# A change to a kernel

A Trainium2 kernel in raw Bass. Each change is traced through the code before it is run; then its result is given, and at the end why.

## The inputs

From the reference program:

~~~python
kernel_name = 'mk_seq_postln_d1_jaxref_r8_f9eae1'
_drawn_inputs = setup_inputs
def setup_inputs(seed: int=0):
    np.random.seed(seed)
    _w = jnp.asarray
    def _L0_attn_setup():
        import jax, jax.numpy as jnp
        import numpy as np
        import math
        B, S, HID = (2, 500, 128)
        H, W, STRIDE = (16, 64, 32)
        D = HID // H
        key = jax.random.key(seed)
        ks = jax.random.split(key, 10)
        std = 0.02
        inp = {'hidden_states': jax.random.normal(ks[0], (B, S, HID), dtype=jnp.float32), 'Wq': jax.random.normal(ks[1], (HID, HID), dtype=jnp.float32) * std, 'bq': jnp.zeros((HID,), dtype=jnp.float32), 'Wk': jax.random.normal(ks[2], (HID, HID), dtype=jnp.float32) * std, 'bk': jnp.zeros((HID,), dtype=jnp.float32), 'Wv': jax.random.normal(ks[3], (HID, HID), dtype=jnp.float32) * std, 'bv': jnp.zeros((HID,), dtype=jnp.float32), 'Wo': jax.random.normal(ks[4], (HID, HID), dtype=jnp.float32) * std, 'bo': jnp.zeros((HID,), dtype=jnp.float32), 'pos_bias': jax.random.normal(ks[5], (H, W, W), dtype=jnp.float32) * std}
        return inp
    _L0_attn_in = _L0_attn_setup()
    def _L0_ffn_setup():
        import jax, jax.numpy as jnp
        import numpy as np
        TOP_K = 2
        key = jax.random.key(seed)
        k0, k1, k2, k3, k4 = jax.random.split(key, 5)
        B, S, D, H, E = (4, 256, 128, 256, 8)
        x = jax.random.normal(k0, (B, S, D), dtype=jnp.float32)
        router_w = jax.random.normal(k1, (E, D), dtype=jnp.float32) * D ** (-0.5)
        w_gate = jax.random.normal(k2, (E, D, H), dtype=jnp.float32) * D ** (-0.5)
        w_up = jax.random.normal(k3, (E, D, H), dtype=jnp.float32) * D ** (-0.5)
        w_down = jax.random.normal(k4, (E, H, D), dtype=jnp.float32) * H ** (-0.5)
        return {'x': x, 'router_w': router_w, 'w_gate': w_gate, 'w_up': w_up, 'w_down': w_down}
    _L0_ffn_in = _L0_ffn_setup()
    _d = {'L0_attn_hidden_states': _L0_attn_in['hidden_states'], 'L0_attn_Wq': _L0_attn_in['Wq'], 'L0_attn_bq': _L0_attn_in['bq'], 'L0_attn_Wk': _L0_attn_in['Wk'], 'L0_attn_bk': _L0_attn_in['bk'], 'L0_attn_Wv': _L0_attn_in['Wv'], 'L0_attn_bv': _L0_attn_in['bv'], 'L0_attn_Wo': _L0_attn_in['Wo'], 'L0_attn_bo': _L0_attn_in['bo'], 'L0_attn_pos_bias': _L0_attn_in['pos_bias'], 'L0_ffn_router_w': _L0_ffn_in['router_w'], 'L0_ffn_w_gate': _L0_ffn_in['w_gate'], 'L0_ffn_w_up': _L0_ffn_in['w_up'], 'L0_ffn_w_down': _L0_ffn_in['w_down']}
    _x0 = _d['L0_attn_hidden_states']
    _d['L0_attn_hidden_states'] = jax.random.normal(jax.random.fold_in(jax.random.key(seed), 1), (32, 256, 128), dtype=_x0.dtype)
    del _x0
    return _d
def setup_inputs(seed=0):
    import zlib
    import numpy as np
    out = dict(_drawn_inputs(seed))
    spreads = {'L0_attn_bq': (0.0, 0.8),
     'L0_attn_bk': (0.0, 2.0),
     'L0_attn_bv': (0.0, 0.1),
     'L0_attn_bo': (0.0, 0.1)}
    factors = {'L0_attn_Wq': 7.716, 'L0_attn_Wk': 7.525, 'L0_attn_pos_bias': 26.638}
    for name, (base, spread) in spreads.items():
        noise = np.random.default_rng([zlib.crc32(name.encode()), seed]).standard_normal(out[name].shape)
        drawn = base * np.exp(spread * noise) if base else spread * noise
        out[name] = jnp.asarray(drawn.astype(out[name].dtype))
    for name, factor in factors.items():
        out[name] = (out[name] * factor).astype(out[name].dtype)
    return out
~~~

## The kernel

This version passes the check below. Parts that the changes do not touch are left out, as marked.

~~~python
from contextlib import ExitStack
import math
import concourse.bass as bass
from concourse import mybir
F32 = mybir.dt.float32
F32R = mybir.dt.float32r
F16 = mybir.dt.float16
BF16 = mybir.dt.bfloat16
U32 = mybir.dt.uint32
I32 = mybir.dt.int32
ALU = mybir.AluOpType
ACT = mybir.ActivationFunctionType
AX_X = mybir.AxisListType.X
P = 128
B, S, DM = 32, 256, 128
H, W, STRIDE = 16, 64, 32
D = DM // H
E, HID = 8, 256
# ... lines 19 to 21 left out
SCALE = 1.0 / float(D) ** 0.5
STEPS = B // 2
TOK = 2 * S
# ... lines 25 to 46 left out
G = 4
C = 4
BY_POOL = (3, 5, 7, 9, 11, 13)
ROUNDS = [(0,), (1,)] + [(n, n + 1) for n in range(2, CHUNKS - 2, 2)] + [(CHUNKS - 2,), (CHUNKS - 1,)]
DEEP = 8
def round_of(k):
    return [n for n, ks in enumerate(ROUNDS) if k in ks][0]
UNITS = [(0, 64), (128, 192), (256, 320), (384, 448), (32, 96), (160, 416), (288, 352)]
NU = len(UNITS)
# ... lines 56 to 62 left out
def build(nc, x, wq, bq, wk, bk, wv, bv, wo, bo, bias, bias_t, rw_t, wg, wu, wd, out):
    scratch = nc.dram_tensor("scratch", (2, 2, 4, C, D * G, TOK), F16, kind="Internal").ap()
# ... lines 65 to 69 left out
    with ExitStack() as ctx:
        def sb(name, shape, dt=F32):
            return ctx.enter_context(nc.sbuf_tensor(name, shape, dt))
        def sem(name):
            return ctx.enter_context(nc.semaphore(name))
# ... lines 75 to 91 left out
        b_q, b_k, b_v, b_qs = (sb(n, [P, 1]) for n in ("b_q", "b_k", "b_v", "b_qs"))
        b_o = sb("b_o", [P, P])
        bias_hl = sb("bias_hl", [P, 2, 1024], F16)
        wgu_sb = sb("wgu_sb", [P, E, 2, 2 * HID])
        wd_sb = sb("wd_sb", [P, E, 2, P])
# ... lines 97 to 104 left out
        def sb(name, shape, dt=F32):
            return attention.enter_context(nc.sbuf_tensor(name, shape, dt))
# ... lines 107 to 109 left out
        qk_f = sb("qk_f", [P, 2, TOK])
        qk_hl = sb("qk_hl", [P, 2, 2, TOK], F16)
        v_sb = sb("v_sb", [P, 2, NU, H, 2, D + 1])
        neg_max = sb("neg_max", [P, 2, 2, NU, H // 2])
        maxt_sb = sb("maxt_sb", [NU * H, P], BF16)
        max_rows = sb("max_rows", [P, NU * H // 2, 64], BF16)
        prob = sb("prob", [P, 2, 1024])
# ... lines 117 to 141 left out
        def reuse(tile, taken_up, *shape):
            n = math.prod(shape)
            part = tile[:, taken_up[0]:taken_up[0] + n]
            taken_up[0] += n
            return part.rearrange("p (a b) -> p a b", b=shape[1]) if len(shape) == 2 else part
        products_in = ExitStack()
        blocks = products_in.enter_context(nc.sbuf_tensor("blocks", [P, 2, 2, G, 4, TOK], F16))
        stack = products_in.enter_context(nc.sbuf_tensor("stack", [P, 2, 2, G, TOK], F16))
        final_y = blocks[:, :, :, :, :, :].rearrange("p m n g j t -> p (m n g j t)").bitcast(F32).rearrange(
            "p (n t c d) -> p n t c d", t=TT, c=TOP, d=DM)
        products_in.close()
        w_slot = sb("w_slot", [P, WBUF, 2, 2 * HID], F32R)
# ... lines 154 to 161 left out
        qk_free = qk_f[:, :, :].rearrange("p n t -> p (n t)")
        hl_free = qk_hl[:, :, :, :].rearrange("p n h t -> p (n h t)").bitcast(F32)
# ... lines 164 to 176 left out
        qk_in, bqk_in, consts_in = sem("qk_in"), sem("bqk_in"), sem("consts_in")
        ident_made, v_cleared = sem("ident_made"), sem("v_cleared")
        bias_in = sem("bias_in")
# ... lines 180 to 187 left out
        qk_ps, qk_copied = sem("qk_ps"), sem("qk_copied")
        v_ps, v_copied = sem("v_ps"), sem("v_copied")
        halves = sem("halves")
# ... lines 191 to 195 left out
        cleared = sem("cleared")
        rows_cleared = sem("rows_cleared")
        s_ready, max_done = sem("s_ready"), sem("max_done")
        maxt_ps, maxt_ready, rows_in = sem("maxt_ps"), sem("maxt_ready"), sem("rows_in")
        st_ready, exp_done, pv_done = sem("st_ready"), sem("exp_done"), sem("pv_done")
# ... lines 201 to 205 left out
        w_in, rw_in = sem("w_in"), sem("rw_in")
# ... lines 207 to 219 left out
        N_QK, N_CONST = 2, 4
        LINKS = 16
        def after(eng, semaphore, count):
            if not isinstance(count, int) or count > 0:
                eng.wait_ge(semaphore, count)
        def settle(eng):
            eng.nop(nofuse=True)
        def there(k):
            return not isinstance(k, int) or k < STEPS
        def all_steps(eng, step):
            for i in range(STEPS):
                step(i, i % 2, i == 0, i == STEPS - 1)
        def scratch_free(eng, k):
            after(eng, s_stacked, 80 * (k - 1))
            settle(eng)
            after(eng, t_stacked, 80 * (k - 1))
            settle(eng)
        def store_half(eng, k, par, n, copies=range(C)):
            eng.wait_ge(halves, 4 * k + 2 * n + 2)
            eng.nop(nofuse=True)
            for c in copies:
                part = c % 2 if n == 0 else c // 2
                eng.dma_start(scratch[par, n, :, c, :, :].rearrange("j r t -> r j t"),
                              qk_hl[:, n, part, :]).then_inc(scratched, 16)
# ... lines 244 to 249 stand in the diff
            nc.gpsimd.wait_ge(rows_made, k + 1)
            settle(nc.gpsimd)
        def scatter(k, n):
            nc.gpsimd.indirect_dma_start(slots, bass.IndirectOffsetOnAxis(ap=slot_at[:, k % 2, n:n + 1], axis=0),
                                         rows_sb[:, k % 2, n // TT, n % TT, :], None).then_inc(scattered[k % 2], 16)
        def ranks_ps(k):
            return bank[1 if there(k + 2) else 0][:, HALF:2 * HALF]
        def residual_ps(k):
            if there(k + 1):
                return [(quarter_ps[:, :, 0:WIDE], 0, TT)]
            return [(bank[0][:, 0:3 * WIDE].rearrange("p (t c) -> p t c", c=WIDE), 0, 3),
                    (o_ps[:, HALF:HALF + WIDE].unsqueeze(1), 3, TT)]
        def table_value(eng, table, s, largest):
            return eng.value_load(table[0:1, s:s + 1], min_val=0, max_val=largest)
# ... lines 264 to 268 left out
        def sb(name, shape, dt=F32):
            return ctx.enter_context(nc.sbuf_tensor(name, shape, dt))
# ... lines 271 to 274 left out
        y_sb = sb("y_sb", [P, 4, TT, DM])
        with nc.Block() as block:
            @block.sync
            def _(sp):
                def load(k):
                    after(sp, xt_ps, k + 1 - XDEEP)
                    settle(sp)
                    after(sp, xb_ready, k + 1 - XDEEP)
                    settle(sp)
                    sp.dma_start(x_sb[:, k % XDEEP, :, :], x_steps[k]).then_inc(x_in[k % XDEEP], 16)
                load(0)
                for n, src in enumerate((wq, wk)):
                    sp.dma_start(qk_f[:, n, 0:P], src).then_inc(qk_in, 16)
# ... lines 288 to 302 stand in the diff
                    store_half(sp, k, par, 1)
                def landed(k):
                    sp.wait_ge(scratched, 16 * 2 * C * (k + 1))
                    settle(sp)
                def stacks(k, par, n, signal, js=range(4)):
# ... lines 308 to 314 stand in the diff
                    for j in js:
                        block_in(sp, par, n, j, signal)
                def stacks_s(k, par):
                    after(sp, s_ready, NU * (k - 1))
                    settle(sp)
                    stacks(k, par, 0, s_stacked)
                def stacks_t(k, par):
# ... lines 322 to 338 stand in the diff
                    if there(i + 1):
                        stacks_t(i + 1, 1 - par)
                    if there(i + 2):
                        halves_out(i + 2, par)
                    if there(i + 2):
# ... lines 344 to 351 stand in the diff
                stacks_t(0, 0)
                load(2)
# ... lines 354 to 362 stand in the diff
                    settle(sp)
                    for n in range(SPARE):
                        at = E * REGION + n * HALF
                        sp.dma_start(slots[at:at + HALF, :].rearrange("(p t) c -> p t c", p=P),
                                     fill[:, n, :, :]).then_inc(filled, 16)
                def expert_fills():
                    sp.wait_ge(fill_made, 3)
                    sp.wait_ge(tables_begun, 1)
                    settle(sp)
                    for e in range(E):
                        at = sp.value_load(fill_at[0:1, e:e + 1], min_val=REGION * e, max_val=REGION * e + N_TOK)
                        sp.dma_start(slots[bass.ds(at, HALF), :].rearrange("(p t) c -> p t c", p=P),
                                     fill[:, e, :, :]).then_inc(filled, 16)
# ... lines 376 to 381 left out
                sp.wait_ge(st_ready, NU * (STEPS - 1))
# ... lines 383 to 405 left out
            def _(pool):
# ... lines 407 to 417 left out
                    link(pool.affine_select(out=fold_f[:, :], in_=fold_f[:, :], compare_op=ALU.not_equal, fill=1.0,
                                            base=base, pattern=[[-1, P]], channel_multiplier=1))
                link(pool.tensor_copy(fold[:, :], fold_f[:, :]))
                windows = half[:, :].rearrange("p (a q) -> p a q", a=2)
                link(pool.memset(half[:, :], 0.0))
                link(pool.affine_select(out=windows, in_=windows, compare_op=ALU.not_equal, fill=1.0, base=0,
                                        pattern=[[-1, 2], [0, 64]], channel_multiplier=1))
                pool.affine_select(out=windows, in_=windows, compare_op=ALU.not_equal, fill=1.0, base=-64,
                                   pattern=[[-1, 2], [0, 64]], channel_multiplier=1).then_inc(first_constants, 1)
                pool.wait_ge(first_constants, 1)
                def add_bias(k, par):
                    pool.wait_ge(x_in[k % XDEEP], 16 * (k // XDEEP + 1))
                    after(pool, res_done, k - 1)
# ... lines 431 to 439 stand in the diff
                        pool.wait_ge(halves, 4 * k + 2 * n + 1)
                        pool.tensor_tensor(qk_hl[:, n, 1, :], qk_f[:, n, :], qk_hl[:, n, 0, :], ALU.subtract).then_inc(halves, 1)
                def deviation(k):
                    pool.wait_ge(mv_done, k + 1)
                    settle(pool)
                    pool.tensor_scalar(ve[:, :], mean_var[:, :, 1], EPS, None, ALU.add).then_inc(ve_done, 1)
                    pool.wait_ge(ve_done, k + 1)
                    after(pool, x1_done, k)
                    settle(pool)
                    pool.tensor_tensor(rstd[:, :], ve[:, :], minus_half[:, :], ALU.pow).then_inc(rstd_done, 1)
                def powers(k):
                    pool.wait_ge(neg_done, k + 1)
                    settle(pool)
                    pool.tensor_tensor(expo[:, :], euler[:, :], neg_top[:, :], ALU.pow).then_inc(expo_done, 1)
                def table_constants():
                    pool.wait_ge(halves, 4 * STEPS)
# ... lines 456 to 464 left out
                def make_fill():
                    pool.wait_ge(st_ready, NU * (STEPS - 1))
# ... lines 467 to 480 left out
                def step(i, par, first, last):
                    if i >= 3:
                        pool.wait_ge(st_ready, NU * i + 1)
                        settle(pool)
                        scatter(i - 3, NU)
                    if there(i + 2):
                        split(i + 2)
# ... lines 488 to 492 left out
                    if there(i + 1):
                        add_bias(i + 1, 1 - par)
# ... lines 495 to 511 left out
                        for n in range(TT, TOP * TT):
                            scatter(i - 2, n)
                        make_fill()
                        routed(i - 1)
                        for n in range(TOP * TT):
                            scatter(i - 1, n)
                    elif i >= 2:
                        for u in range(4, NU):
                            behind(i, u)
                            scatter(i - 2, u)
                link(pool.memset(v_sb[:, :, :, :, :, :], 0.0))
                for a in range(2):
                    for par in range(2):
# ... lines 525 to 533 stand in the diff
                               allow_small_or_imprecise_dtypes=True))
                link(pool.memset(ones[:, :], 1.0))
                link(pool.affine_select(out=tri[:, :], in_=ones[:, :], compare_op=ALU.is_gt, fill=0.0, base=0,
                                        pattern=[[1, P]], channel_multiplier=-1))
                for par in range(2):
# ... lines 539 to 544 stand in the diff
                for n, shares in enumerate(SHARES):
                    for q in range(4):
                        link(pool.tensor_scalar(diag[32 * q:32 * q + 32, q // 2, n, :], fold_f[32 * q:32 * q + 32, 0:64],
                                                shares[q % 2], None, ALU.mult))
                pool.memset(member[:, :, :], 0.0).then_inc(constants, 1)
                pool.wait_ge(constants, 1)
                all_steps(pool, step)
                for s in range(SLOT_CHUNKS):
                    results_out(s)
                    if s == 0:
                        deviation(STEPS - 1)
                    if s == 4:
                        powers(STEPS - 1)
# ... lines 558 to 567 left out
                def powers2(r, ks):
                    n, at = len(ks), slice(ks[0] % DEEP, ks[0] % DEEP + len(ks))
# ... lines 570 to 578 left out
                pool.wait_ge(halves_made, 1)
                for r, ks in enumerate(ROUNDS):
                    for k in ROUNDS[r + 1] if r + 1 < len(ROUNDS) else ():
                        if k in BY_POOL:
                            choices(k)
                    powers2(r, ks)
            @block.scalar
            def _(act):
                act.wait_ge(qk_in, 16 * N_QK)
                for n, w in enumerate((w_q, w_k)):
                    act.copy(w[:, :].rearrange("p (r j) -> p r j", j=4),
                             qk_f[:, n, 0:P].rearrange("p (j r) -> p r j", j=4)).then_inc(w_turned, 1)
                def xt_copy(k, par):
# ... lines 592 to 599 stand in the diff
                def values_of(par, units, quarter, a, src, tiles, rows=32):
                    dst = slice(32 * quarter, 32 * quarter + rows)
                    return act.copy(v_sb[dst, par, units, :, a, 0:D],
                                    quarter_ps[32 * src:32 * src + rows, tiles, 0:P].rearrange("p t (h d) -> p t h d", d=D))
                def v_copy(k, par, part):
                    if part == 0:
                        act.wait_ge(v_ps, k + 1)
                        after(act, pv_done, NU * (k - 1))
                        act.copy(x_logit[:, k % 2, :, :], quarter_ps[:, :, DM:WIDE])
                        for a in range(2):
                            values_of(par, slice(0, TT), 2 * a, a, 2 * a, slice(0, TT), 64)
                    elif part == 1:
                        for quarter in range(2):
                            values_of(par, slice(TT, NU), quarter, 0, quarter + 1, slice(0, 3))
                    else:
                        values_of(par, slice(4, 7, 2), 2, 1, 3, slice(0, 3, 2))
                        values_of(par, slice(4, 7, 2), 3, 1, 0, slice(1, 4, 2))
                        values_of(par, slice(5, 6), 2, 1, 1, slice(3, 4))
                        values_of(par, slice(5, 6), 3, 1, 2, slice(3, 4)).then_inc(v_copied, 1)
# ... lines 619 to 622 left out
                def norm(k, ts):
# ... lines 624 to 627 left out
                    for t in ts:
                        last = act.activation(rows_sb[:, k % 2, 0, t, 0:DM], res[:, t, :], ACT.Identity,
                                              bias=shift1[:, t:t + 1], scale=rstd[:, t:t + 1])
                    if ts[-1] == TT - 1:
                        last.then_inc(x1_done, 1)
                def ctx_copy(k):
                    act.wait_ge(ctx_done, NU * (k + 1))
                    after(act, wo_ps, k)
                    act.activation(ctxt_sb[:, :], ctx_ps[:, :], ACT.Identity, bias=b_v[:, :], scale=1.0).then_inc(ctxt_ready, 1)
                def step(i, par, first, last):
                    if not first:
                        ctx_copy(i - 1)
                    for u in range(NU):
                        act.wait_ge(st_ready, NU * i + u + 1)
                        after(act, pv_done, NU * i + u - 1)
                        act.activation(prob[:, (par + u) % 2, :], turned_scores(i, u)[:, :, :].rearrange("p b c -> p (b c)"),
                                       ACT.Exp).then_inc(exp_done, 1)
                        if u == 0 and first:
                            xt_copy(2, 0)
                        if u == (1 if first else 0) and there(i + 2):
                            qk_copy(i + 2)
                        if 2 <= u < 5 and there(i + 1):
                            v_copy(i + 1, 1 - par, u - 2)
# ... lines 651 to 658 left out
                    if there(i + 3):
                        xt_copy(i + 3, 1 - par)
                def weights_high(e):
                    if e == 0:
                        act.wait_ge(w_in, 48)
                    act.copy(wgu_sb[:, e, 0, :].bitcast(F32R), wgu_sb[:, e, 1, :]).then_inc(w_high, 1)
                def expert_of(s):
                    return table_value(act, expert_at, s, E - 1)
                def weights_in(s, e):
                    after(act, up_ps, s + 1 - WBUF)
                    settle(act)
                    act.copy(w_slot[:, s % WBUF, :, :], wgu_sb[:, e, :, :]).then_inc(w_ready, 1)
                def high(s):
                    act.wait_ge(xt2_ps, s + 1)
                    after(act, up_ps, s + 1 - HBUF)
                    settle(act)
                    act.copy(x_hi[:, s % HBUF, :], turned_ps(s)).then_inc(x_high, 1)
                def silu(s):
                    act.wait_ge(gate_ps, s + 1)
                    after(act, h_done, s - 1)
                    act.activation(silu_sb[:, s % 2, :], (score_ps, scoret_ps)[s % 2][:, 0, :], ACT.Silu).then_inc(silu_done, 1)
                xt_copy(0, 0)
                act.wait_ge(bqk_in, 32)
# ... lines 682 to 702 stand in the diff
                ctx_copy(STEPS - 1)
                high(1)
                weights_in(1, expert_of(1))
                for s in range(SLOT_CHUNKS):
                    if s + 2 < SLOT_CHUNKS:
                        if s + 2 == FIRST:
                            act.wait_ge(tables, 2)
                        e = expert_of(s + 2)
                    silu(s)
                    if s + 2 < SLOT_CHUNKS:
                        high(s + 2)
                        weights_in(s + 2, e)
                    if s in (5, 6):
                        norm(STEPS - 1, (0, 1) if s == 5 else (2, 3))
                for n in range(RBUF):
                    act.wait_ge(result_out[n], 16 * HT * len(range(n, SLOT_CHUNKS, RBUF)))
                    settle(act)
                for k in range(AHEAD):
                    act.dma_start(final_y[:, k, :, :, :].rearrange("p t c d -> p (t c d)"),
                                 results_steps[k]).then_inc(final_in[k], 16)
                for k in range(CHUNKS):
                    act.wait_ge(shift2_done, round_of(k) + 1)
                    after(act, y_out[k % 4], 16 * (k // 4))
                    for t in range(TT if k < CHUNKS - 1 else 2):
                        last = act.activation(y_sb[:, k % 4, t, :], total_sb[:, k % DEEP, t, :], ACT.Identity,
                                              bias=shift2[:, k % DEEP, t:t + 1], scale=rstd2[:, k % DEEP, t:t + 1])
# ... lines 729 to 744 stand in the diff
                dve.tensor_tensor(bias_hl[64:128, 1, :], prob[64:128, 1, :], bias_hl[64:128, 1, :],
                                  ALU.subtract).then_inc(dve_made, 1)
                dve.memset(ctxt_sb[:, 2 * P:3 * P], 1.0).then_inc(sums_made, 1)
                dve.wait_ge(sums_made, 1)
                dve.wait_ge(rw_in, 32)
# ... lines 750 to 756 stand in the diff
                                      AX_X, ALU.max, negate=True).then_inc(max_done, 1)
                def max_copy(k):
                    dve.wait_ge(maxt_ps, k + 1)
                    after(dve, rows_in, 32 * k)
                    dve.tensor_copy(maxt_sb[:, :], bank[0][0:NU * H, 0:P]).then_inc(maxt_ready, 1)
                def normalise(i, par, u):
                    n = NU * i + u
                    dve.wait_ge(pv_done, n + 1)
                    o = o_ps[:, 0:144].rearrange("p (h a d) -> p h a d", h=8, a=2)
                    dve.reciprocal(recip[:, :, :], o[:, :, :, D]).then_inc(recip_done, 1)
                    dve.wait_ge(recip_done, n + 1)
                    after(dve, ctx_done, n - 1)
                    dve.tensor_tensor(o_sb[:, (par + u) % 2, :, :, :].rearrange("p a h d -> p h a d"), o[:, :, :, 0:D],
# ... lines 770 to 802 left out
                def top_a(k):
# ... lines 804 to 810 left out
                    link(dve.tensor_tensor(logit[:, :, :], sum_logit[:, :, :], mean_logit[:, :, :], ALU.subtract), k, 2)
# ... lines 812 to 906 left out
                def weights_low(e):
                    dve.wait_ge(w_high, e + 1)
                    settle(dve)
                    dve.tensor_tensor(wgu_sb[:, e, 1, :], wgu_sb[:, e, 1, :], wgu_sb[:, e, 0, :],
                                      ALU.subtract).then_inc(w_low, 1)
# ... lines 912 to 916 left out
                def count_known(par):
# ... lines 918 to 921 left out
                    tied(dve.tensor_tensor(taken, counts[:, par, :], region, ALU.subtract))
# ... lines 923 to 937 left out
                def count_rest(par):
                    dve.tensor_copy(fill_at[:, :], counts[:, par, :]).then_inc(tables_begun, 1)
                    tied(dve.scalar_tensor_tensor(out=taken, in0=counts[:, par, :], scalar=float(HALF - 1), in1=region,
                                                  op0=ALU.add, op1=ALU.subtract))
# ... lines 942 to 947 left out
                def count_done():
                    tied(dve.tensor_tensor(ahead, full, cum, ALU.subtract))
# ... lines 950 to 952 left out
                def count_left():
                    tied(dve.tensor_reduce(rem, over, AX_X, ALU.add))
                    tied(dve.tensor_tensor(rem, rem, first_of[:, 0:E], ALU.subtract))
                    tied(dve.tensor_tensor(rise, first_of[:, 0:E], first_of[:, 1:E + 1], ALU.subtract))
# ... lines 957 to 982 left out
                def low(s):
# ... lines 984 to 986 left out
                    dve.tensor_tensor(x_lo[:, s % HBUF, :], turned_ps(s), x_hi[:, s % HBUF, :].bitcast(F32),
                                      ALU.subtract).then_inc(x_low, 1)
# ... lines 989 to 992 left out
                    dve.tensor_tensor(h_sb[:, s % HBUF, :, :].rearrange("p c t -> p (c t)"), silu_sb[:, s % 2, :],
                                      (score_ps, scoret_ps)[s % 2][:, 1, :], ALU.mult).then_inc(h_done, 1)
                def scale(s):
                    dve.wait_ge(y_ps, s + 1)
                    after(dve, result_out[s % RBUF], 16 * HT * (s // RBUF))
                    settle(dve)
                    y = (o_ps, ctx_ps)[s % 2]
                    dve.tensor_copy(result_at[s % RBUF][:, :], xin[:, s % XBUF, :, DM + 1])
                    for t in range(HT):
                        last = dve.scalar_tensor_tensor(out=scaled_sb[:, s % RBUF, t, :], in0=y[:, t * P:(t + 1) * P],
                                                        scalar=xin[:, s % XBUF, t, DM:DM + 1], in1=xin[:, s % XBUF, t, 0:DM],
                                                        op0=ALU.mult, op1=ALU.add)
                    last.then_inc(scaled, 1)
# ... lines 1006 to 1011 stand in the diff
                for s in range(SLOT_CHUNKS):
                    if s >= LATE:
                        scale(s - LATE)
                    hidden(s)
                    if s + 2 < SLOT_CHUNKS:
                        low(s + 2)
                    if s == 0:
                        residual(STEPS - 1, 1)
                        deviations(STEPS - 1)
                    if s == 4:
                        shift_x1(STEPS - 1)
                    if s == 8:
                        second_rows(STEPS - 1)
# ... lines 1025 to 1058 left out
                def shift(r, ks):
                    at = slice(ks[0] % DEEP, ks[0] % DEEP + len(ks))
# ... lines 1061 to 1067 left out
                for r, ks in enumerate(ROUNDS):
# ... lines 1069 to 1090 left out
                for t in range(2, TT):
                    last = dve.tensor_scalar(y_sb[:, k % 4, t, :], total_sb[:, k % DEEP, t, :], mv2[:, k % DEEP, t, 0:1],
                                             rstd2[:, k % DEEP, t:t + 1], ALU.subtract, ALU.mult)
                last.then_inc(last_rows, 1)
            @block.tensor
            def _(pe):
                pe.wait_ge(ident_made, 1)
                def turn_x(k, par):
                    pe.wait_ge(x_in[k % XDEEP], 16 * (k // XDEEP + 1))
                    if k == 1:
                        pe.wait_ge(qk_copied, 2)
                    elif k >= 2:
# ... lines 1103 to 1107 left out
                def project_qk(k, par):
                    after(pe, maxt_ready, k - 1)
                    pe.wait_ge(xt_ready, k + 1)
                    if k == 1:
                        pe.wait_ge(qk_copied, 2)
                    for n, w in enumerate((w_q, w_k)):
# ... lines 1114 to 1116 left out
                def router_products():
                    pe.wait_ge(rw_in, 32)
                    pe.wait_ge(wo_turned, 1)
                    pe.wait_ge(sums_made, 2)
                    for n, part in enumerate((0, 2, 1)):
                        last = pe.matmul(o_ps[:, n * E:(n + 1) * E], ctxt_sb[:, part * P:(part + 1) * P], w_v[:, DM:WIDE],
# ... lines 1123 to 1136 left out
                def project_v(k, par):
                    if k >= 2:
                        pe.wait_ge(res_done, k - 1)
                    else:
                        pe.wait_ge(qk_copied, 2 * (k + 2))
# ... lines 1142 to 1145 left out
                def products(ps, par, u, a_of, b_of):
                    for g in range(G):
                        for n in range(2):
                            k = slice(64 * n, 64 * n + 64)
                            for a in range(2):
                                t0 = UNITS[u][a]
                                last = pe.matmul(ps[64 * a:64 * a + 64, n, 2 * g * W:2 * (g + 1) * W],
                                                 stack[k, par, a_of, g, t0:t0 + W],
                                                 blocks[k, par, b_of, g, 2 * n:2 * n + 2, t0:t0 + W],
# ... lines 1155 to 1163 left out
                def bias_t(i, u):
# ... lines 1165 to 1172 left out
                def scores_t(i, par, u):
                    if u == 0:
                        pe.wait_ge(t_stacked, 80 * (i + 1))
                        pe.wait_ge(rows_in, 32 * (i + 1))
                    for n in range(2):
                        for a in range(2):
                            rows = slice(64 * a, 64 * a + 64)
                            pe.matmul(turned_scores(i, u)[rows, n, :], half[64 * n:64 * n + 64, rows],
                                      max_rows[64 * n:64 * n + 64, 8 * u:8 * u + 8, :].rearrange("p h q -> p (h q)"),
                                      start=False, stop=False, skip_group_check=True)
                    products(turned_scores(i, u), par, u, 1, 0).then_inc(st_ready, 1)
                def values(i, par, u):
# ... lines 1185 to 1189 left out
                    if u < 3:
                        for pair in range(H // 2):
                            cols = slice(18 * pair, 18 * pair + 18)
                            for quarter in range(4):
                                rows = slice(32 * quarter, 32 * quarter + 32)
                                h, q0 = 2 * pair + quarter // 2, 32 * (quarter % 2)
                                last = pe.matmul(o_ps[rows, cols], prob[:, (par + u) % 2, h * W + q0:h * W + q0 + 32],
                                                 v_sb[:, par, u, h, :, :].rearrange("p a d -> p (a d)"), start=True, stop=True)
                    else:
                        for h in range(H):
                            rows = slice(64 * (h % 2), 64 * (h % 2) + 64)
                            cols = slice(18 * (h // 2), 18 * (h // 2) + 18)
                            last = pe.matmul(o_ps[rows, cols], prob[:, (par + u) % 2, h * W:(h + 1) * W],
                                             v_sb[:, par, u, h, :, :].rearrange("p a d -> p (a d)"), start=True, stop=True)
                    last.then_inc(pv_done, 1)
                def context(i, par, u):
# ... lines 1206 to 1209 left out
                    for a in range(2):
                        t0 = UNITS[u][a]
                        for e in range(2):
                            rows = slice(64 * e, 64 * e + 64)
                            last = pe.matmul(ctx_ps[rows, t0:t0 + W],
# ... lines 1215 to 1218 left out
                def project_out(k):
                    pe.wait_ge(ctxt_ready, k + 1)
                    if there(k + 1):
                        pe.wait_ge(maxt_ready, k + 2)
                    after(pe, chain, LINKS * (k - 1) + 13)
                    if there(k + 3):
                        pe.wait_ge(qk_copied, 2 * (k + 4))
# ... lines 1226 to 1236 left out
                def step(i, par, first, last):
                    for u in range(TURNS):
                        if u < NU:
                            if u or first:
                                bias_t(i, u)
# ... lines 1242 to 1249 left out
                        if u == 0:
                            if first:
                                turn_x(2, 0)
                            elif last:
                                project_out(i - 1)
                            elif there(i + 2):
# ... lines 1256 to 1260 left out
                        if u == NU + 1:
                            if there(i + 1):
                                bias_t(i + 1, 0)
# ... lines 1264 to 1283 left out
                def turn(s):
# ... lines 1285 to 1289 left out
                    elif s == 2 * HT * HBUF:
# ... lines 1291 to 1296 left out
                def gate_up(s):
# ... lines 1298 to 1301 left out
                    for n, signal in ((0, gate_ps), (1, up_ps)):
                        for hh in range(2):
                            cols = slice(n * HID + hh * P, n * HID + hh * P + P)
# ... lines 1305 to 1309 left out
                def down(s, e):
                    pe.wait_ge(h_done, s + 1)
                    after(pe, scaled, s - 1)
                    if s == 0:
                        pe.wait_ge(res_done, STEPS)
                    y = (o_ps, ctx_ps)[s % 2]
                    for t in range(HT):
                        cols = slice(t * P, (t + 1) * P)
                        for c in range(2):
                            last = pe.matmul(y[:, cols], h_sb[:, s % HBUF, c, cols], wd_sb[:, e, c, :],
                                             start=(c == 0), stop=(c == 1))
                    last.then_inc(y_ps, 1)
                for k in range(2):
                    turn_x(k, k)
                    project_qk(k, k)
                pe.wait_ge(first_constants, 1)
                pe.wait_ge(consts_in, 16 * N_CONST)
                pe.wait_ge(rw_in, 16)
                project_v(0, 0)
                pe.transpose(o_ps[:, HALF:HALF + P], w_o[:, 0:DM], ident[:, :]).then_inc(wo_ps1, 1)
                pe.wait_ge(dve_made, 2)
                for v in range(NU):
                    bias_s(0, v, (score_ps, scoret_ps)[v % 2], 1)
                    scores(0, 0, v, (score_ps, scoret_ps)[v % 2])
                turn_maxima(0, 0)
                router_products()
                all_steps(pe, step)
                turn(1)
                pe.wait_ge(tables, 1)
                e_of = None
                for s in range(SLOT_CHUNKS):
                    if s == FIRST:
                        pe.wait_ge(tables, 2)
                    e_before, e_of = e_of, table_value(pe, expert_at, s, E - 1)
# ... lines 1344 to 1353 left out
def kernel(**inputs):
# ... lines 1355 to 1359 left out
    qk = np.array([8 * (4 * g + j) + d for j in range(4) for d in range(D) for g in range(G)])
    order = np.empty(H, int)
    for j in range(4):
        for g in range(G):
# ... lines 1364 to 1366 left out
    bias = a["pos_bias"][order]
    arrays = {
        "x": a["hidden_states"], "wq": a["Wq"][:, qk], "bq": a["bq"][qk], "wk": a["Wk"][:, qk], "bk": a["bk"][qk],
        "wv": a["Wv"][:, vals], "bv": a["bv"][turned], "wo": a["Wo"][turned], "bo": a["bo"],
        "bias": bias.transpose(1, 0, 2).reshape(W, H * W), "bias_t": bias.transpose(2, 0, 1).reshape(W, H * W),
        "rw_t": a["router_w"].T, "wg": a["w_gate"], "wu": a["w_up"], "wd": a["w_down"],
# ... lines 1373 to 1383 left out
~~~

## The check

Each version is built for the chip and then run in the instruction-level simulator with its race detector on. The run must end, and the outputs must be finite and agree with the reference within bounds. A version can fail by a data race, a semaphore race, a deadlock, NaN or inf, wrong values, a read of memory that it has not written, or a refusal by the build. The simulator fills memory that was never written with NaN and refuses most reads of bytes that still belong to an earlier tile.

## Change 1, to the kernel above

~~~diff
--- before.py
+++ after.py
@@ -244,6 +244,13 @@
         def block_in(eng, par, n, j, signal):
             eng.dma_start(blocks[32 * j:32 * j + 32, par, 1 - n, :, j, :],
                           scratch[par, 1 - n, j].rearrange("c (d g) t -> (c d) g t", g=G)).then_inc(signal, 16)
+        def maxima_in(eng, k):
+            after(eng, st_ready, NU * k)
+            settle(eng)
+            eng.wait_ge(maxt_ready, k + 1)
+            settle(eng)
+            for a in range(2):
+                eng.dma_start(max_rows[a:a + 65:64, :, :], maxt_sb[:, 64 * a:64 * a + 64]).then_inc(rows_in, 16)
         def routed(k):
             nc.gpsimd.wait_ge(chain, LINKS * (k + 1))
             settle(nc.gpsimd)
@@ -288,15 +295,16 @@
                 for dst, src in ((b_q, bq), (b_k, bk)):
                     sp.dma_start(dst[:, :], src.rearrange("(j r a) -> r j a", j=4, a=1),
                                  allow_slow_non_contiguous=True).then_inc(bqk_in, 16)
+                load(1)
+                for n, src in ((0, bias), (1, bias_t)):
+                    for rows in (0, 64):
+                        sp.dma_start(prob[rows:rows + 64, n, :], src).then_inc(bias_in, 16)
                 for dst, src in ((w_v, wv), (w_o, wo)):
                     sp.dma_start(dst[:, 0:DM], src).then_inc(consts_in, 16)
                 sp.dma_start(b_v[:, :], bv.rearrange("(p a) -> p a", a=1)).then_inc(consts_in, 16)
                 sp.dma_start(b_o[:, :], bo.rearrange("(a d) -> a d", a=1).to_broadcast([P, DM])).then_inc(consts_in, 16)
                 sp.dma_start(w_v[:, DM:WIDE], rw_t).then_inc(rw_in, 16)
                 sp.dma_start(b_oc[:, :], bo.rearrange("(p a) -> p a", a=1)).then_inc(rw_in, 16)
-                for n, src in ((0, bias), (1, bias_t)):
-                    for rows in (0, 64):
-                        sp.dma_start(prob[rows:rows + 64, n, :], src).then_inc(bias_in, 16)
                 def halves_out(k, par):
                     scratch_free(sp, k)
                     store_half(sp, k, par, 0)
@@ -308,7 +316,7 @@
                     after(sp, signal, 80 * k)
                     settle(sp)
                     if isinstance(k, int) and k < 2:
-                        sp.wait_ge(cleared, k + 1)
+                        sp.wait_ge(cleared, 2 * k + n + 1)
                         settle(sp)
                     sp.dma_start(stack[:, par, n, :, :],
                                  scratch[par, n].rearrange("j c (d g) t -> (j c d) g t", g=G)).then_inc(signal, 16)
@@ -322,17 +330,13 @@
                     after(sp, st_ready, NU * (k - 1))
                     settle(sp)
                     stacks(k, par, 1, t_stacked)
-                def weights():
-                    sp.dma_start(wgu_sb[:, :, 1, 0:HID], wg.rearrange("e d h -> d e h")).then_inc(w_in, 16)
-                    sp.dma_start(wgu_sb[:, :, 1, HID:2 * HID], wu.rearrange("e d h -> d e h")).then_inc(w_in, 16)
-                    sp.dma_start(wd_sb[:, :, :, :], wd.rearrange("e (n p) d -> p e n d", p=P)).then_inc(w_in, 16)
-                def rows(k):
-                    after(sp, st_ready, NU * k)
-                    settle(sp)
-                    sp.wait_ge(maxt_ready, k + 1)
-                    settle(sp)
-                    for a in range(2):
-                        sp.dma_start(max_rows[a:a + 65:64, :, :], maxt_sb[:, 64 * a:64 * a + 64]).then_inc(rows_in, 16)
+                def weights(n):
+                    if n == 0:
+                        sp.dma_start(wgu_sb[:, :, 1, 0:HID], wg.rearrange("e d h -> d e h")).then_inc(w_in, 16)
+                    elif n == 1:
+                        sp.dma_start(wgu_sb[:, :, 1, HID:2 * HID], wu.rearrange("e d h -> d e h")).then_inc(w_in, 16)
+                    else:
+                        sp.dma_start(wd_sb[:, :, :, :], wd.rearrange("e (n p) d -> p e n d", p=P)).then_inc(w_in, 16)
                 def step(i, par, first, last):
                     if there(i + 3):
                         load(i + 3)
@@ -344,8 +348,9 @@
                         landed(i + 2)
                         stacks_s(i + 2, par)
                     if there(i + 1):
-                        rows(i + 1)
-                load(1)
+                        maxima_in(sp, i + 1)
+                    if 1 <= i < 4:
+                        weights(i - 1)
                 store_half(sp, 0, 0, 0)
                 landed(0)
                 stacks(0, 0, 0, s_stacked, range(2))
@@ -354,9 +359,6 @@
                 store_half(sp, 1, 1, 0)
                 landed(1)
                 stacks_s(1, 1)
-                sp.wait_ge(rows_cleared, 1)
-                rows(0)
-                weights()
                 all_steps(sp, step)
                 def spare_fills():
                     sp.wait_ge(fill_made, 2)
@@ -431,9 +433,9 @@
                     settle(pool)
                     pool.tensor_tensor(xb_sb[:, par, :, :], x_sb[:, k % XDEEP, :, :],
                                        b_o[:, :].unsqueeze(1).to_broadcast([P, TT, P]), ALU.add).then_inc(xb_ready, 1)
-                def split(k, ns=range(2)):
+                def split(k):
                     after(pool, scratched, 16 * 2 * C * k)
-                    for n in ns:
+                    for n in range(2):
                         pool.wait_ge(qk_copied, 2 * k + n + 1)
                         settle(pool)
                         pool.tensor_copy(qk_hl[:, n, 0, :], qk_f[:, n, :]).then_inc(halves, 1)
@@ -525,9 +527,7 @@
                         link(pool.memset(v_sb[64 * a:64 * a + 64, par, :, :, a, D:D + 1], 1.0))
                 pool.memset(euler[:, :], EULER).then_inc(v_cleared, 1)
                 pool.wait_ge(v_cleared, 1)
-                split(0, (0,))
-                pool.wait_ge(consts_in, 16 * N_CONST)
-                add_bias(0, 0)
+                pool.wait_ge(halves, 4)
                 link(pool.iota(lane[:, :], pattern=[[1, E]], base=0, channel_multiplier=0,
                                allow_small_or_imprecise_dtypes=True))
                 link(pool.iota(counts[:, 1, :], pattern=[[REGION, E]], base=0, channel_multiplier=0,
@@ -539,6 +539,8 @@
                     for c in range(TOP):
                         link(pool.iota(rows_sb[:, par, c, :, DM + 1], pattern=[[TOP * P, TT]], base=TOP * TOK * par + c,
                                        channel_multiplier=TOP, allow_small_or_imprecise_dtypes=True))
+                pool.wait_ge(consts_in, 16 * N_CONST)
+                add_bias(0, 0)
                 split(1)
                 pool.memset(max_rows[:, :, :], 0.0).then_inc(rows_cleared, 1)
                 link(pool.memset(diag[:, :, :, :], 0.0))
@@ -592,8 +594,9 @@
                     act.wait_ge(xt_ps, k + 1)
                     after(act, v_ps, k - 1)
                     act.copy(xt_sb[:, par, :], bank[1][:, :]).then_inc(xt_ready, 1)
-                def qk_copy(k):
-                    for n, (b, s) in enumerate(((b_qs, SCALE), (b_k, 1.0))):
+                def qk_copy(k, ns=range(2)):
+                    for n in ns:
+                        b, s = ((b_qs, SCALE), (b_k, 1.0))[n]
                         act.wait_ge(qk_ps, 2 * k + n + 1)
                         after(act, halves, 4 * k - 2 + 2 * n)
                         act.activation(qk_f[:, n, :], bank[n][:, :], ACT.Identity, bias=b[:, :], scale=s).then_inc(qk_copied, 1)
@@ -682,21 +685,25 @@
                 act.mul(b_qs[:, :], b_q[:, :], SCALE).then_inc(bqs_ready, 1)
                 act.wait_ge(bqs_ready, 1)
                 qk_copy(0)
+                xt_copy(1, 1)
                 store_half(act, 0, 0, 1)
-                xt_copy(1, 1)
+                qk_copy(1, (0,))
                 act.wait_ge(cleared, 1)
                 act.wait_ge(scratched, 16 * 2 * C)
                 act.nop(nofuse=True)
                 for j in range(2, 4):
                     block_in(act, 0, 0, j, s_stacked)
-                qk_copy(1)
+                qk_copy(1, (1,))
                 act.wait_ge(consts_in, 16 * N_CONST)
                 act.wait_ge(v_cleared, 1)
-                for part in range(3):
+                v_copy(0, 0, 0)
+                store_half(act, 1, 1, 1)
+                for part in range(1, 3):
                     v_copy(0, 0, part)
-                store_half(act, 1, 1, 1)
                 act.wait_ge(wo_ps1, 1)
                 act.copy(ctxt_sb[:, 0:P], o_ps[:, HALF:HALF + P]).then_inc(wo_turned, 1)
+                act.wait_ge(rows_cleared, 1)
+                maxima_in(act, 0)
                 router_sums()
                 all_steps(act, step)
                 high(0)
@@ -729,16 +736,19 @@
                     last.then_inc(y_done, 1)
             @block.vector
             def _(dve):
-                def clear(par):
-                    dve.memset(blocks[:, par, :, :, :, :].rearrange("p n g j t -> p (n g j t)").bitcast(F32),
-                               0.0).then_inc(cleared, 1)
-                clear(0)
-                dve.wait_ge(qk_copied, 2)
-                dve.wait_ge(halves, 2)
-                settle(dve)
-                dve.tensor_copy(qk_hl[:, 1, 0, :], qk_f[:, 1, :]).then_inc(halves, 1)
-                dve.wait_ge(halves, 3)
-                dve.tensor_tensor(qk_hl[:, 1, 1, :], qk_f[:, 1, :], qk_hl[:, 1, 0, :], ALU.subtract).then_inc(halves, 1)
+                def clear(par, n, groups=slice(0, G)):
+                    return dve.memset(blocks[:, par, n, groups, :, :].rearrange("p g j t -> p (g j t)").bitcast(F32), 0.0)
+                def split_first(n):
+                    dve.wait_ge(qk_copied, n + 1)
+                    settle(dve)
+                    dve.tensor_copy(qk_hl[:, n, 0, :], qk_f[:, n, :]).then_inc(halves, 1)
+                    dve.wait_ge(halves, 2 * n + 1)
+                    dve.tensor_tensor(qk_hl[:, n, 1, :], qk_f[:, n, :], qk_hl[:, n, 0, :], ALU.subtract).then_inc(halves, 1)
+                clear(0, 1).then_inc(cleared, 1)
+                clear(0, 0, slice(0, G // 2))
+                split_first(0)
+                split_first(1)
+                clear(0, 0, slice(G // 2, G)).then_inc(cleared, 1)
                 dve.wait_ge(bias_in, 64)
                 dve.tensor_copy(bias_hl[:, :, :], prob[:, :, :]).then_inc(dve_made, 1)
                 dve.wait_ge(dve_made, 1)
@@ -750,7 +760,7 @@
                 settle(dve)
                 dve.tensor_scalar(ctxt_sb[:, P:2 * P], ctxt_sb[:, 2 * P:3 * P], b_oc[:, 0:1], None,
                                   ALU.mult).then_inc(sums_made, 1)
-                clear(1)
+                clear(1, 1).then_inc(cleared, 1)
                 def maximum(k, par, v, ps=score_ps):
                     dve.wait_ge(s_ready, NU * k + v + 1)
                     dve.tensor_reduce(neg_max[:, par, :, v, :], ps[:, :, :].rearrange("p b (h k) -> p b h k", k=W),
@@ -1006,6 +1016,7 @@
                 for v in range(NU):
                     maximum(0, 0, v, (score_ps, scoret_ps)[v % 2])
                 max_copy(0)
+                clear(1, 0).then_inc(cleared, 1)
                 all_steps(dve, step)
                 low(0)
                 low(1)
~~~

### Trace

1. Hunks in order.
 - `maxima_in(eng, k)` replaces SP's `rows`: maxt_sb to max_rows, `rows_in`.
 - SP loads: `load(1)` and the four prob bias loads go ahead of the constants.
 - `stacks`: the wait on `cleared` becomes `2 * k + n + 1`.
 - `weights` is cut into three parts, sent after steps 1 to 3; `rows(0)` and its `rows_cleared` wait leave SP.
 - Pool: `split(0, (0,))` goes, `wait_ge(halves, 4)` comes in, `add_bias(0, 0)` moves down.
 - Act: `qk_copy` takes `ns`; the preamble is reordered; `maxima_in(act, 0)` is added.
 - DVE: `clear(par, n, groups)` makes four counts; `split_first(0)` and `split_first(1)`; `clear(1, 0)` goes after `max_copy(0)`.

2. Do the new `cleared` counts name the right half of blocks? `block_in` with n writes `blocks[..., par, 1 - n, ...]`. DVE increments for (0,1), (0,0), (1,1), (1,0), giving 1, 2, 3, 4.
 - `stacks(0,0,0)` waits 1 and writes blocks[0,1].
 - `stacks_t(0,0)` waits 2 and writes blocks[0,0].
 - `stacks_s(1,1)` waits 3 and writes blocks[1,1].
 - `stacks_t(1,1)` waits 4 and writes blocks[1,0].
 - Act waits `cleared` 1 and writes blocks[0,1] at j = 2, 3.

 All five match. For k ≥ 2, the `s_ready`/`st_ready` waits protect the readers instead.

3. `clear(0, 0, slice(0, G // 2))` carries no increment. Is it covered by count 2? It precedes `clear(0, 0, slice(G // 2, G)).then_inc(cleared, 1)` on VectorE, whose queue the Trainium skill gives as strict FIFO. The two slices are groups 0:2 and 2:4, each 2·4·512 = 4096 fp16, or 2048 fp32 after the bitcast. They are contiguous and together cover the half.

4. `halves` at step 0. DVE waits `qk_copied` 1, copies (1), waits `halves` 1, subtracts (2); then waits `qk_copied` 2, copies (3), waits 3, subtracts (4). Can another engine's increment meet one of these waits? Pool's first increments are in `split(1)`, which comes after its `pool.wait_ge(halves, 4)`. So counts 1 to 4 are DVE's and 5 to 8 Pool's. The read after write within DVE has a semaphore wait each time.

5. Stores and reuse of qk_hl. `store_half(sp,0,0,0)` waits 2; `store_half(act,0,0,1)` waits 4. `split(1)` overwrites qk_hl after `scratched` 16·2·4·1 = 128, the sum of eight stores of 16. Stores of k = 1 need `halves` 6, which lies behind that wait, so 128 cannot be filled by later stores. The write of qk_hl is ordered.

6. qk_f reuse. `qk_copy(1, (0,))` waits `halves` 4−2+0 = 2, after both DVE reads of qk_f[:,0]. `qk_copy(1, (1,))` waits 4, after both reads of qk_f[:,1]. The `qk_copied` counts stay 3, then 4, in order. Pool's `split(1)` asks for 3 and 4.

7. Is there a cycle in Act's new preamble? `xt_copy(1, 1)` needs `turn_x(1)`, which waits `qk_copied` 2, already given. `store_half(act,0,0,1)` needs only DVE's split. `qk_copy(1,(0,))` needs `project_qk(1)`, which waits `xt_ready` 2, just given. `scratched` 128 needs SP's store (`halves` 2) and Act's own. `v_copy(0,0,0)` needs `project_v(0)`: `qk_copied` 4 is given, and `consts_in` and `rw_in` come from loads SP issued earlier. `store_half(act,1,1,1)` needs `halves` 8 from Pool, whose path is `halves` 4, iotas, `consts_in`, `add_bias(0)`, `scratched` 128 and `qk_copied` 4. None of these lies behind Act's store.

8. `maxima_in(act, 0)` adds a wait for `maxt_ready` 1. Could PE be stopped by Act there? PE's order is `project_v`, the w_o transpose, `dve_made` 2, seven `scores`, `turn_maxima(0, 0)`, then `router_products`. The last waits `wo_turned`, which Act gives before `maxima_in`. The scores need the step-0 stack and blocks transfers: one stack and four block DMAs, 5·16 = 80, two of the blocks from Act earlier. DVE reaches `max_copy(0)` after bias_in, rw_in 32 and `clear(1, 1)`, none waiting on `router_sums`. The body of `turn_maxima` is left out; in the printed order nothing Act still owes is awaited.

9. SP against the delayed `clear(1, 0)`. SP in step 0 waits `cleared` 4, which follows `max_copy(0)`. Does that need anything SP issues later? `scores(0)` needs `stacks(0,0,0,...)`, already issued, and the bias and constants, issued at the start. `landed(1)` needs Act's k = 1 store, placed before Act waits on maxima. SP therefore arrives at step 0 and the count comes.

10. max_rows. Pool's memset gives `rows_cleared`; Act waits it, then writes two rows for 32. SP's `maxima_in(sp, 1)` no longer waits it directly. It waits `st_ready` 7, and `scores_t(0)` waited `rows_in` 32, which implies the clear and Act's writes. The second pair, behind these waits, raises `rows_in` to 64, so the two queues' increments are ordered. `max_copy(1)` waits `rows_in` 32 before overwriting maxt_sb.

11. Waits removed from SP: `rows_cleared` and `maxt_ready` 1 before step 0. `load(3)` has xt_ps and xb_ready waits; `stacks_t(1)` has `t_stacked` 80 and `cleared` 4, with `landed(1)` earlier on SP; `halves_out(2)` has `scratch_free`, 80 and 80; `stacks_s(2)` has `s_ready` 7. None leaned on the removed waits.

12. `add_bias(0, 0)` comes later. `load(2)` may wait on `xb_ready`, depending on XDEEP, whose line is left out. Pool's path to `add_bias(0)` needs only `halves` 4 and `consts_in`, both independent of SP after that point. The constants' wait stands directly in front of it.

13. prob is filled earlier, by the same four DMAs. DVE waits `bias_in` 64; the first Exp waits `st_ready` 1, behind PE's `dve_made` 2. No earlier user of prob is printed.

14. Weights: three DMAs of 16, the last after `maxima_in(sp, 4)`, i.e. `st_ready` 28. Act's `weights_high(0)` waits `w_in` 48. If called before the sixth of step 3's exponentials, Act would hold PE, `st_ready` 28 would not come, and SP would not send the third part. The call site is among the lines left out, so this stays open; no printed line shows an early call. The destinations wgu_sb and wd_sb come from the outer context, not the closed `products_in` region.

15. Legality: the new DVE split is the same tensor_copy and subtract on SBUF that the old DVE code ran for n = 1. The DMAs leave from Act, which already issues them. No allocation grows.

16. Weighing: the riskiest new access is the DMA into blocks[1,0] against its late clear, closed by `sp.wait_ge(cleared, 2 * k + n + 1)` at 4. Next is max_rows written from two queues, closed by `st_ready` behind `rows_in` 32. The only open point is the hidden place of `weights_high(0)`. The forecast is that the version passes.

Verdict before the run: it passes the check (chance of passing: 86 in 100).

### Result

The version failed with a semaphore race.

~~~text
SemaphoreRace: PE (I-10213) waits for semaphore $161 rw_in >= 16, which can be met by SP (I-70) (incremented it to 16) and also by SP (I-71) (incremented it to 32): on hardware the wait may pass after either.
~~~

## Trying a fix

The message concerns PE's preamble line `pe.wait_ge(rw_in, 16)` in front of `project_v(0, 0)`. SP sends two DMAs on `rw_in`: `rw_t` into w_v (I-70, to 16) and `b_oc` (I-71, to 32). Nothing orders the second's increments after the first's, or after PE's wait, so 16 does not identify `rw_t`. The count was weak before; the moved `load(1)` likely exposed it. PE waits for that load's `x_in[1]` in `turn_x(1)`, and it used to be issued behind both DMAs; now it is issued ahead of them. The repair must make PE wait for the full total, 32, as DVE and `router_products` already do. That keeps the new load order and needs no semaphore. The printed waits on `consts_in`, `bias_in`, `bqk_in` and `w_in` already ask for full totals.

~~~diff
--- before.py
+++ after.py
@@ -1336,5 +1336,5 @@
                 pe.wait_ge(first_constants, 1)
                 pe.wait_ge(consts_in, 16 * N_CONST)
-                pe.wait_ge(rw_in, 16)
+                pe.wait_ge(rw_in, 32)
                 project_v(0, 0)
                 pe.transpose(o_ps[:, HALF:HALF + P], w_o[:, 0:DM], ident[:, :]).then_inc(wo_ps1, 1)
~~~

At 32 both `rw_in` DMAs are counted and no further increment exists, so no other one can meet the wait. SP issues both without a wait on `project_v`, so no cycle arises, and w_v's router columns have landed. No space or total changes. The remaining risk is a second fault hidden behind this early one, chiefly the unprinted place of `weights_high(0)` against the staggered `w_in` loads, or a count in the reordered preamble. A pass is expected. Chance of passing: 86 in 100.

The patched version passed the check.

The run confirms that the full count removes the reported race and that no second fault shows; it does not show what ordered the old count, and the patched version was not run on a chip. The patch cures the fault. It gives up at most `project_v(0, 0)` starting before the `b_oc` transfer lands. "The repair must make PE wait for the full total, 32" is too strong: a separate semaphore for `rw_t` would serve too.

## Why change 1 failed

A count below the total of several transfers in flight names none of them. An increment that a wait did not count is safe when it is ordered after the wait or after the increments counted. Before the change, likely the arrival of `load(1)`, issued behind both transfers, stood in for that order; no message states this.

On a chip the wait may pass after either too (not run). The Trainium skill's DMA page says completion is not FIFO per issuing engine, and that early completions of one transfer can fill the count of another sharing its semaphore. The wait for 16 does not by itself show that `w_v[:, DM:WIDE]` has landed; Act's copy of `quarter_ps[:, :, DM:WIDE]` shows that those columns are used. The earlier kernel may have been safe there: by the same page each engine's increment lands only after its earlier writes, so a `load(1)` over all 16 engines would have covered both. That spread depends on `x_steps`, whose definition is not printed.

The trace in hindsight. Step 7 stopped short: "`consts_in` and `rw_in` come from loads SP issued earlier". That is true and answers whether the count would arrive, but not which transfer a count of 16 stands for. The count was never set against its increments. DVE's `dve.wait_ge(rw_in, 32)` and the same wait in `router_products` show the full total in print, which marks PE's 16 as a partial count.

Step 11 listed the waits removed from SP but did not ask what `load(1)` had given by standing after the `rw_in` transfers. Step 1 noted the move, and no later step followed it to PE's wait in `turn_x(1)`. Step 9's "issued at the start" likewise answers only whether the counts come.

Step 10's "writes two rows for 32" is false: each of the two DMAs writes two rows, 0 and 64 and then 1 and 65, so four rows are written for 32. The count is right, and the slip has no part in the failure.

The riskiest accesses in step 16, blocks and `max_rows`, are not what the message reports. Its claim that `weights_high(0)` was the only open point was false, since the partial count on `rw_in` was open too, and so its forecast was wrong. The open point of step 14, `weights_high(0)`, is unchanged in the patched version, which ran to its end.

To carry over. When DMA issues are reordered, compare each wait on a semaphore shared by several transfers with the sum of their increments. A partial count names no transfer unless the increments it leaves out are ordered after the wait or after the ones it counts, and a later load that the waiting engine already awaited may have been all that made it safe.
